# A change to a kernel

A Trainium2 kernel in Tile for eight cores. Each change is traced through the code before it is run; then its result is given, and at the end why.

## The inputs

From the reference program:

~~~python
kernel_name = 'mk_adj_ffn_d1_adj_r2_e00a68'
~~~

The reference program's inputs, by name, type and shape, before any split over the cores:

~~~text
x: bfloat16 [10000, 128]
adj: bfloat16 [10000, 10000]
L0_gnn_item_feat: bfloat16 [10000, 128]
L0_gnn_W_item: bfloat16 [128, 128]
L0_gnn_b_item: bfloat16 [128]
L0_gnn_W_user: bfloat16 [128, 128]
L0_gnn_b_user: bfloat16 [128]
L0_ffn_gate_w: bfloat16 [128, 8]
L0_ffn_gate_b: bfloat16 [8]
L0_ffn_w1: bfloat16 [8, 128, 512]
L0_ffn_b1: bfloat16 [8, 512]
L0_ffn_w2: bfloat16 [8, 512, 128]
L0_ffn_b2: bfloat16 [8, 128]
~~~

## The kernel

This version passes the check below.

~~~python
import heapq
import concourse.bass as bass
from concourse import mybir
DT = mybir.dt
ACTF = mybir.ActivationFunctionType
OP = mybir.AluOpType
AX = mybir.AxisListType
ET = mybir.EngineType
BF, F32, U32, I32 = DT.bfloat16, DT.float32, DT.uint32, DT.int32
N, D, F, E = 10000, 128, 512, 8
CAP = 1563
Q = 2496
NB = 39
REM = N - 4 * Q
NCH = 10
NP = 3
PB = NB // NP
FMAX = 3.4028234663852886e38
BATCHES = ((0, 1, 2, 3), (4, 5, 6, 7))
DENSE = (8, 9)
NA = 8
W = 2 * D + 2
def input_shard_spec():
    return {}
def rows_of(k):
    return (1024 * k, 128) if k < 9 else (9216, 98)
def kernel(tc, ins, outs):
    nc = tc.nc
    adj = ins["adj"]
    feat = ins["L0_gnn_item_feat"]
    x = ins["x"]
    out = outs[0]
    pid = nc.sync.snap(nc.sync.partition_id())
    base128 = nc.sync.snap(pid * 128)
    base98 = nc.sync.snap(pid * 98)
    apid = nc.scalar.snap(nc.scalar.partition_id())
    abase128 = nc.scalar.snap(apid * 128)
    abase98 = nc.scalar.snap(apid * 98)
    def row_slice(k, lo=0, n=None):
        b, r = rows_of(k)
        return bass.ds((base128 if k < 9 else base98) + (b + lo), r if n is None else n)
    with (
        tc.sbuf_pool(name="const", bufs=1) as cp,
        tc.sbuf_pool(name="nat", bufs=7) as natp,
        tc.sbuf_pool(name="tt", bufs=3) as ttp,
        tc.sbuf_pool(name="work", bufs=2) as wp,
        tc.psum_pool(name="acc", bufs=2) as accp,
        tc.psum_pool(name="f1", bufs=2) as f1p,
        tc.psum_pool(name="y", bufs=1) as yp,
        tc.psum_pool(name="yd", bufs=1) as ydp,
        tc.psum_pool(name="tp", bufs=2) as tpp,
        tc.manual_schedule(engines={ET.PE, ET.DVE, ET.Activation, ET.SP}),
    ):
        fn = cp.tile([128, NB, W], BF, name="fn")
        nc.gpsimd.memset(fn[:, :, 0:1], 1.0)
        nc.gpsimd.memset(fn[:, :, W - 1 : W], 1.0)
        def load_f(i):
            b0, b1 = i * PB, (i + 1) * PB
            for a in range(4):
                src = feat[a * Q : (a + 1) * Q, :].rearrange("(b q e) k -> q b (e k)", q=32, e=2)
                (nc.scalar if a % 2 else nc.sync).dma_start(
                    out=fn[32 * a : 32 * a + 32, b0:b1, 1 : W - 1], in_=src[:, b0:b1]
                )
        nats = {}
        def load_nat(i):
            k, p = divmod(i, NP)
            t = natp.tile([128, 4, PB * 64], BF, name="nat")
            nats[i] = t
            if k == 9:
                nc.gpsimd.memset(t[:, 3].bitcast(U32), 0)
            for a in range(4):
                cols = slice(a * Q + p * PB * 64, a * Q + (p + 1) * PB * 64)
                P = slice(32 * a, 32 * a + 32)
                if k < 9:
                    nc.sync.dma_start(
                        out=t[P], in_=adj[row_slice(k), cols].rearrange("(g s) c -> s g c", s=32)
                    )
                else:
                    nc.sync.dma_start(
                        out=t[P, 0:3], in_=adj[row_slice(k, 0, 96), cols].rearrange("(g s) c -> s g c", s=32)
                    )
                    nc.sync.dma_start(out=t[32 * a : 32 * a + 2, 3], in_=adj[row_slice(k, 96, 2), cols])
        xin = cp.tile([128, NCH, D], BF, name="xin")
        rem = cp.tile([128, NCH, REM], BF, name="rem")
        nc.gpsimd.memset(xin[:, 9], 0.0)
        nc.gpsimd.memset(rem[:, 9], 0.0)
        wi = cp.tile([128, 128], BF, name="wi")
        wu = cp.tile([128, 128], BF, name="wu")
        frem = cp.tile([REM, W // 2 + 1], BF, name="frem")
        nc.gpsimd.memset(frem[:], 0.0)
        nc.gpsimd.memset(frem[:, 0:1], 1.0)
        nc.gpsimd.dma_start(out=frem[:, 1 : D + 1], in_=feat[4 * Q : N, :])
        nc.gpsimd.dma_start(out=wu[:], in_=ins["L0_gnn_W_user"][:, :])
        nc.gpsimd.dma_start(out=wi[:], in_=ins["L0_gnn_W_item"][:, :])
        load_f(0)
        load_nat(0)
        nc.scalar.dma_start(
            out=xin[:, 0:9],
            in_=x[0:9216, :].rearrange("(k c p) d -> (c p) k d", c=8, p=128)[bass.ds(abase128, 128)],
        )
        nc.scalar.dma_start(out=xin[:98, 9], in_=x[bass.ds(abase98 + 9216, 98), :])
        load_f(1)
        load_nat(1)
        load_f(2)
        nc.scalar.dma_start(
            out=rem[:, 0:9],
            in_=adj[0:9216, 4 * Q : N].rearrange("(k c p) d -> (c p) k d", c=8, p=128)[bass.ds(abase128, 128)],
        )
        nc.scalar.dma_start(out=rem[:98, 9], in_=adj[bass.ds(abase98 + 9216, 98), 4 * Q : N])
        load_nat(2)
        bias3_h = cp.tile([3, D], BF, name="bias3_h")
        nc.gpsimd.dma_start(out=bias3_h[0:2], in_=ins["L0_gnn_b_item"][:].partition_broadcast(2))
        nc.gpsimd.dma_start(out=bias3_h[2:3], in_=ins["L0_gnn_b_user"][:].unsqueeze(0))
        gw_h = cp.tile([128, E], BF, name="gw_h")
        nc.gpsimd.dma_start(out=gw_h[:], in_=ins["L0_ffn_gate_w"][:, :])
        gb_h = cp.tile([1, E], BF, name="gb_h")
        nc.gpsimd.dma_start(out=gb_h[:], in_=ins["L0_ffn_gate_b"][:].unsqueeze(0))
        b1_h = cp.tile([128, E, 4], BF, name="b1_h")
        nc.gpsimd.dma_start(out=b1_h[:], in_=ins["L0_ffn_b1"].rearrange("e (p c) -> p e c", c=4))
        b2_h = cp.tile([E, D], BF, name="b2_h")
        nc.gpsimd.dma_start(out=b2_h[:], in_=ins["L0_ffn_b2"][:, :])
        b2r = cp.tile([1, E, D], BF, name="b2r")
        nc.gpsimd.dma_start(out=b2r[:].rearrange("p e d -> p (e d)"), in_=ins["L0_ffn_b2"].rearrange("e d -> (e d)").unsqueeze(0))
        w1 = cp.tile([128, E, F], BF, name="w1")
        w2 = cp.tile([128, E, 4, D], BF, name="w2")
        def load_w(h):
            es = slice(4 * h, 4 * h + 4)
            nc.sync.dma_start(out=w1[:, es], in_=ins["L0_ffn_w1"][es].rearrange("e d f -> d e f"))
            nc.sync.dma_start(
                out=w2[:, es].rearrange("p e c d -> p e (c d)"),
                in_=ins["L0_ffn_w2"][es].rearrange("e (p c) d -> p e (c d)", c=4),
            )
        onesf = cp.tile([128, 128], F32, name="onesf")
        nc.gpsimd.memset(onesf[:], 1.0)
        idf = cp.tile([128, 128], F32, name="idf")
        nc.gpsimd.affine_select(idf[:], onesf[:], pattern=[[1, 128]], compare_op=OP.is_equal, fill=0.0, base=0, channel_multiplier=-1)
        idb = cp.tile([128, 128], BF, name="idb")
        nc.gpsimd.tensor_copy(idb[:], idf[:])
        zrow = cp.tile([1, W // 2 + 1], BF, name="zrow")
        nc.gpsimd.memset(zrow[:], 0.0)
        mhalf = cp.tile([128, 1], F32, name="mhalf")
        nc.gpsimd.memset(mhalf[:], -0.5)
        tri = cp.tile([128, 128], BF, name="tri")
        nc.gpsimd.affine_select(tri[:], onesf[:], pattern=[[1, 128]], compare_op=OP.is_ge, fill=0.0, base=0, channel_multiplier=-1)
        oneb = cp.tile([128, 128], BF, name="oneb")
        nc.gpsimd.memset(oneb[:], 1.0)
        ioti = cp.tile([128, 512], I32, name="ioti")
        nc.gpsimd.iota(ioti[:], pattern=[[1, 512]], base=0, channel_multiplier=0)
        iot = cp.tile([128, E], F32, name="iot")
        nc.gpsimd.tensor_copy(iot[:], ioti[:, 0:E])
        iot16 = cp.tile([128, 512], DT.float16, name="iot16")
        nc.gpsimd.tensor_copy(iot16[:], ioti[:])
        bias3 = cp.tile([3, D], F32, name="bias3")
        nc.gpsimd.tensor_copy(bias3[:], bias3_h[:])
        gw = cp.tile([128, E], F32, name="gw")
        nc.gpsimd.tensor_copy(gw[:], gw_h[:])
        gb = cp.tile([1, E], F32, name="gb")
        nc.gpsimd.tensor_copy(gb[:], gb_h[:])
        b1 = cp.tile([128, E, 4], F32, name="b1")
        nc.gpsimd.tensor_copy(b1[:], b1_h[:])
        xsT = cp.tile([128, 1024], BF, name="xsT")
        nc.gpsimd.memset(xsT[:], 0.0)
        xsE = cp.tile([128, E, 512], BF, name="xsE")
        ysT = cp.tile([128, 1024], BF, name="ysT")
        nc.gpsimd.memset(ysT[:], 0.0)
        rsT = cp.tile([3, 2, 128], F32, name="rsT")
        nc.gpsimd.memset(rsT[:], 1.0)
        KE = NA * E
        eqm = cp.tile([KE, E], F32, name="eqm")
        nc.gpsimd.memset(eqm[:], 0.0)
        for k in range(NA):
            nc.gpsimd.affine_select(eqm[:], eqm[:], pattern=[[-1, E]], compare_op=OP.not_equal, fill=1.0, base=-E * k, channel_multiplier=1)
        ltm = cp.tile([KE, NA + 1], F32, name="ltm")
        nc.gpsimd.affine_select(ltm[:], onesf[:KE, : NA + 1], pattern=[[E, NA + 1]], compare_op=OP.is_gt, fill=0.0, base=0, channel_multiplier=-1)
        eqk = cp.tile([KE, NA + 1], F32, name="eqk")
        nc.gpsimd.affine_select(eqk[:], onesf[:KE, : NA + 1], pattern=[[E, NA + 1]], compare_op=OP.is_gt, fill=0.0, base=E, channel_multiplier=-1)
        nc.gpsimd.tensor_tensor(eqk[:], eqk[:], ltm[:], op=OP.subtract)
        mlt = cp.tile([KE, NA + 1, E], F32, name="mlt")
        meq = cp.tile([KE, NA + 1, E], F32, name="meq")
        for dst, src in ((mlt, ltm), (meq, eqk)):
            nc.gpsimd.tensor_tensor(
                dst[:], src[:].unsqueeze(2).to_broadcast([KE, NA + 1, E]),
                eqm[:].unsqueeze(1).to_broadcast([KE, NA + 1, E]), op=OP.mult,
            )
        mk = cp.tile([KE, 16], F32, name="mk")
        nc.gpsimd.memset(mk[:, 0:8], 1.0)
        nc.gpsimd.memset(mk[:, 8:16], 0.0)
        ppid = nc.gpsimd.snap(nc.gpsimd.partition_id())
        mpid = cp.tile([KE, 8], F32, name="mpid")
        nc.gpsimd.tensor_copy(mpid[:], mk[:, bass.ds(8 - ppid, 8)])
        tr = nc.tensor.transpose
        flip = [0]
        def evac(dst, src):
            flip[0] ^= 1
            if flip[0]:
                nc.vector.tensor_copy(dst, src)
            else:
                nc.scalar.copy(dst, src)
        wiT = cp.tile([128, 128], F32, name="wiT")
        wuT = cp.tile([128, 128], BF, name="wuT")
        b2T = cp.tile([128, E], F32, name="b2T")
        def weights_gen():
            pw = tpp.tile([128, 1024], BF, name="tp")
            tr(pw[:, 0:128], wi[:], idb[:])
            tr(pw[:, 128:256], wu[:], idb[:])
            tr(pw[:, 256 : 256 + E], b2_h[:], idb[:E, :E])
            nc.scalar.copy(wiT[:], pw[:, 0:128])
            nc.scalar.copy(wuT[:], pw[:, 128:256])
            nc.scalar.copy(b2T[:], pw[:, 256 : 256 + E])
            yield 1
        xhT = cp.tile([128, NCH, 128], BF, name="xhT")
        remT = cp.tile([REM, NCH, 128], BF, name="remT")
        def ln_stats(src):
            st = wp.tile([128, 6], F32, name="st")
            nc.vector.bn_stats(st[:], src)
            mv = wp.tile([128, 2], F32, name="mv", bufs=4)
            nc.vector.bn_aggr(mv[:], st[:])
            rs = wp.tile([128, 1], F32, name="rs", bufs=4)
            nc.gpsimd.tensor_scalar(rs[:], mv[:, 1:2], 1e-5, None, op0=OP.add)
            nc.gpsimd.tensor_tensor(rs[:], rs[:], mhalf[:], op=OP.pow)
            return mv, rs
        xst = cp.tile([128, NCH, 2], F32, name="xst")
        xrs = cp.tile([128, NCH], F32, name="xrs")
        def stats_gen():
            for k in range(NCH):
                st = wp.tile([128, 6], F32, name="st")
                nc.vector.bn_stats(st[:], xin[:, k])
                nc.vector.bn_aggr(xst[:, k], st[:])
                use(dve=0.28)
                yield 0.5
            nc.gpsimd.tensor_scalar(xrs[:], xst[:, :, 1], 1e-5, None, op0=OP.add)
            nc.gpsimd.tensor_tensor(xrs[:], xrs[:], mhalf[:].to_broadcast([128, NCH]), op=OP.pow)
            for k in range(NCH):
                start(prep_gen(k), ("prep", k), 1.0 + 2.0 * k)
        def prep_gen(k):
            xh = wp.tile([128, D], BF, name="xh")
            nc.gpsimd.tensor_scalar(xh[:], xin[:, k], xst[:, k, 0:1], xrs[:, k : k + 1], op0=OP.subtract, op1=OP.mult)
            yield 1.5
            pt = tpp.tile([128, 1024], BF, name="tp")
            tr(pt[:, 0:128], xh[:], idb[:])
            tr(pt[:REM, 128:256], rem[:, k], idb[:])
            nc.scalar.copy(xhT[:, k], pt[:, 0:128])
            nc.scalar.copy(remT[:, k], pt[:REM, 128:256])
            use(pe=0.2)
        x1 = cp.tile([128, NCH, D], F32, name="x1")
        z = cp.tile([128, NCH, D], F32, name="z")
        xnb = cp.tile([128, NA, D], BF, name="xnb")
        oh = cp.tile([128, 2, NCH, E], BF, name="oh")
        ohu = cp.tile([128, len(DENSE), E], U32, name="ohu")
        prb = cp.tile([128, NCH], F32, name="prb")
        rank = cp.tile([128, NCH], F32, name="rank")
        nc.gpsimd.memset(oh[:, 0, 9], 0.0)
        accs = {}
        tts, tend, prog = {}, {}, [0]
        def transpose_gen():
            for i in range(NI):
                while prog[0] < i - 2:
                    yield 0.3
                for half in range(2):
                    while max(arr[i], dve_free[0]) > now[0]:
                        yield max(arr[i], dve_free[0]) - now[0]
                    if half == 0:
                        tts[i] = ttp.tile([128, PB, 4, 32], U32, name="tt")
                    b = slice(0, 7) if half == 0 else slice(7, PB)
                    nc.vector.transpose(
                        out=tts[i][:, b], in_=nats[i][:].bitcast(U32).rearrange("p g (b w) -> p b g w", w=32)[:, b]
                    )
                    use(dve=0.95)
                    tend[i, half] = dve_free[0] + 0.15
                if i + NBUF < NI:
                    load_nat(i + NBUF)
                if i in (1, 3):
                    load_w(i // 2)
        def main_gen():
            for i in range(NI):
                k, p = divmod(i, NP)
                prog[0] = i
                for b in range(PB):
                    while (i, b // 7) not in tend or max(tend[i, b // 7], pe_free[0]) > now[0]:
                        yield max(tend.get((i, b // 7), now[0] + 0.2), pe_free[0]) - now[0]
                    if b == 0:
                        ttb = tts[i][:].bitcast(BF).rearrange("p b g (s e) -> p b (g s) e", e=2)
                        if p == 0:
                            accs[k] = accp.tile([128, W // 2 + 1], F32, name="acc")
                            nc.tensor.matmul(accs[k][:], lhsT=zrow[:, 0:128], rhs=zrow[:], start=True, stop=False)
                    for e in range(2):
                        nc.tensor.matmul(
                            accs[k][:, e : e + D + 1], lhsT=ttb[:, b, :, e],
                            rhs=fn[:, p * PB + b, e * (D + 1) : (e + 1) * (D + 1)], start=False, stop=False,
                        )
                    use(pe=0.135)
                if p == NP - 1:
                    start(post_gen(k), ("post", k), 0.2)
        def post_gen(k):
            r = rows_of(k)[1]
            nc.tensor.matmul(accs[k][:], lhsT=remT[:, k], rhs=frem[:], start=False, stop=True)
            ag = wp.tile([128, W // 2 + 1], F32, name="ag")
            nc.scalar.copy(ag[:], accs[k][:])
            yield 0.9
            pa = tpp.tile([128, 256], F32, name="tp")
            tr(pa[0:2, 128:256], ag[:, 0 : D + 2 : D + 1], idf[:])
            tr(pa[:, 0:128], ag[:, 1 : D + 1], idf[:])
            nc.scalar.copy(rsT[0:2, k % 2], pa[0:2, 128:256])
            agT = wp.tile([128, 128], F32, name="agT")
            nc.scalar.copy(agT[:], pa[:, 0:128])
            use(pe=0.3)
            yield 1.1
            px = tpp.tile([128, 128], F32, name="tp")
            nc.tensor.matmul(px[:], lhsT=xhT[:, k], rhs=wuT[:], start=True, stop=False)
            nc.tensor.matmul(px[:], lhsT=rsT[:, k % 2], rhs=bias3[:], start=False, stop=False)
            nc.tensor.matmul(px[:], lhsT=agT[:], rhs=wiT[:], start=False, stop=True)
            use(pe=0.45)
            yield 0.7
            nc.vector.scalar_tensor_tensor(x1[:, k], px[:], 0.0, xin[:, k], op0=OP.max, op1=OP.add)
            mv, rs = ln_stats(x1[:, k])
            use(dve=0.5)
            yield 1.9
            xn = wp.tile([128, D], F32, name="xn")
            nc.vector.tensor_scalar(xn[:], x1[:, k], mv[:, 0:1], rs[:], op0=OP.subtract, op1=OP.mult)
            if k < NA:
                nc.gpsimd.tensor_copy(xnb[:, k], xn[:])
            use(dve=0.26)
            yield 0.8
            pn = tpp.tile([128, 128], F32, name="tp")
            tr(pn[:], xn[:], idf[:])
            xnT = wp.tile([128, 128], F32, name="xnT")
            nc.scalar.copy(xnT[:], pn[:])
            if k in DENSE:
                xnTb = wp.tile([128, 128], BF, name="xnTb")
                nc.scalar.copy(xnTb[:], pn[:])
                waiting.append((dense_gen(k, xnTb), ("dense", k)))
                next_dense()
            use(pe=0.12)
            yield 0.9
            pl = tpp.tile([128, 512], F32, name="tp")
            nc.tensor.matmul(pl[:, 0:E], lhsT=xnT[:], rhs=gw[:], start=True, stop=False)
            nc.tensor.matmul(pl[:, 0:E], lhsT=onesf[0:1, :], rhs=gb[:], start=False, stop=True)
            lg = wp.tile([128, E], F32, name="lg")
            nc.scalar.copy(lg[:], pl[:, 0:E])
            use(pe=0.05)
            yield 0.6
            mx = wp.tile([128, 8], F32, name="mx")
            nc.vector.max(mx[:], lg[:])
            ix = wp.tile([128, 8], U32, name="ix")
            nc.vector.max_index(ix[:], mx[:], lg[:])
            ixf = wp.tile([128, 1], F32, name="ixf")
            nc.vector.tensor_copy(ixf[:], ix[:, 0:1])
            nc.vector.tensor_scalar(oh[:r, 0, k], iot[:r, 0:E], ixf[:r], None, op0=OP.is_equal)
            if k in DENSE:
                nc.vector.tensor_scalar(ohu[:, k - NA], iot[:, 0:E], ixf[:], None, op0=OP.is_equal)
            else:
                nc.vector.tensor_scalar(oh[:r, 1, k], iot[:r, 0:E], ixf[:r], None, op0=OP.is_gt)
            ng = wp.tile([128, 1], F32, name="ng")
            nc.gpsimd.tensor_scalar(ng[:], mx[:, 0:1], -1.0, None, op0=OP.mult)
            ex = wp.tile([128, E], F32, name="ex")
            se = wp.tile([128, 1], F32, name="se")
            use(dve=0.6)
            yield 1.3
            nc.scalar.activation(ex[:], lg[:], ACTF.Exp, bias=ng[:], accum_out=se[:])
            yield 0.3
            pc = tpp.tile([128, 512], F32, name="tp")
            nc.tensor.matmul(pc[:, 0:E], lhsT=tri[:], rhs=oh[:, 0, k], start=True, stop=True)
            yield 0.6
            junk = wp.tile([128, E], F32, name="junk")
            nc.vector.scalar_tensor_tensor(
                junk[:], pc[:, 0:E], 1.0, oh[:, 0, k], op0=OP.mult, op1=OP.mult, accum_out=rank[:, k : k + 1]
            )
            nc.vector.reciprocal(prb[:, k : k + 1], se[:])
        def nan_to_num(dst, yb):
            fin = wp.tile([128, D], U32, name="fin")
            nc.vector.tensor_scalar(fin[:], yb, 0.0, 0.0, op0=OP.mult, op1=OP.is_equal)
            t1 = wp.tile([128, D], F32, name="t1")
            nc.gpsimd.tensor_scalar(t1[:], yb, FMAX, 1e4, op0=OP.is_gt, op1=OP.mult)
            t2 = wp.tile([128, D], F32, name="t2")
            nc.gpsimd.tensor_scalar(t2[:], yb, -FMAX, -1e4, op0=OP.is_lt, op1=OP.mult)
            nc.gpsimd.tensor_tensor(dst, t1[:], t2[:], op=OP.add)
            return fin
        def dense_gen(k, xnTb):
            last = k == NCH - 1
            hids, pys = {}, {}
            ysel = wp.tile([128, D], F32, name="ysel")
            nc.vector.memset(ysel[:], 0.0)
            def ff1(e):
                hids[e] = wp.tile([128, 4, 128], BF, name="hidd", bufs=4)
                p1 = f1p.tile([128, 512], F32, name="f1")
                for c in range(4):
                    nc.tensor.matmul(p1[:, 128 * c : 128 * c + 128], lhsT=w1[:, e, c::4], rhs=xnTb[:], start=True, stop=True)
                for c in range(4):
                    src = p1[:, 128 * c : 128 * c + 128]
                    if e % 2 if last else e % 4 == 3:
                        nc.vector.tensor_scalar(hids[e][:, c], src, b1[:, e, c : c + 1], 0.0, op0=OP.add, op1=OP.max)
                    else:
                        nc.scalar.activation(hids[e][:, c], src, ACTF.Relu, bias=b1[:, e, c : c + 1])
            def ff2(e):
                if e % 4 == 0:
                    pys[e // 4] = ydp.tile([128, 512], F32, name="yd")
                    nc.tensor.matmul(
                        pys[e // 4][:], lhsT=oneb[0:1, :], rhs=b2r[:, e : e + 4].rearrange("p e d -> p (e d)"),
                        start=True, stop=False,
                    )
                py = pys[e // 4][:, D * (e % 4) : D * (e % 4) + D]
                for c in range(4):
                    nc.tensor.matmul(py, lhsT=hids[e][:, c], rhs=w2[:, e, c], start=False, stop=(e % 4 == 3 and c == 3))
            def select(h):
                for e in range(4 * h, 4 * h + 4):
                    nc.vector.copy_predicated(
                        ysel[:], ohu[:, k - NA, e : e + 1].to_broadcast([128, D]), pys[h][:, D * (e % 4) : D * (e % 4) + D]
                    )
            for e in range(E + 2):
                if e < E:
                    ff1(e)
                    use(pe=0.27)
                    yield 0.6
                if e >= 2:
                    ff2(e - 2)
                    use(pe=0.27)
                    yield 0.6
                if e == 5:
                    select(0)
            select(1)
            use(dve=0.8)
            yb = wp.tile([128, D], F32, name="yb")
            nc.vector.tensor_scalar(yb[:], ysel[:], prb[:, k : k + 1], None, op0=OP.mult)
            fin = nan_to_num(z[:, k], yb[:])
            use(dve=0.4)
            yield 2.5
            nc.vector.copy_predicated(z[:, k], fin[:], yb[:])
        def batch_gen(bi_):
            ks = BATCHES[bi_]
            nt = len(ks)
            ceng = nc.gpsimd
            T = 128 * nt
            run = wp.tile([128, 4, E], BF, name="run")
            tot = wp.tile([128, 2, E], BF, name="tot")
            nc.gpsimd.tensor_tensor(tot[:], oh[:, :, ks[0]], oh[:, :, ks[1]], op=OP.add)
            for k in ks[2:]:
                nc.gpsimd.tensor_tensor(tot[:], tot[:], oh[:, :, k], op=OP.add)
            nc.gpsimd.tensor_copy(run[:, 0], tot[:, 1])
            for i in range(1, nt):
                nc.gpsimd.tensor_tensor(run[:, i], run[:, i - 1], oh[:, 0, ks[i - 1]], op=OP.add)
            yield 1.5
            ps = tpp.tile([128, 512], F32, name="tp")
            nc.tensor.matmul(ps[:, 0 : 2 * E], lhsT=oneb[:], rhs=tot[:].rearrange("p h e -> p (h e)"), start=True, stop=True)
            nc.tensor.matmul(
                ps[:, 64 : 64 + nt * E], lhsT=oneb[:], rhs=run[:, 0:nt].rearrange("p i e -> p (i e)"),
                start=True, stop=True,
            )
            use(pe=0.1)
            yield 0.7
            reg_i = wp.tile([1, 2 * E], I32, name="reg_i")
            nc.vector.tensor_scalar(reg_i[:, 0:E], ps[0:1, 0:E], 1.0, None, op0=OP.max)
            nc.vector.tensor_copy(reg_i[:, E : 2 * E], ps[0:1, E : 2 * E])
            slot = wp.tile([128, 4], F32, name="slot")
            for i, k in enumerate(ks):
                junk = wp.tile([128, E], F32, name="junk")
                nc.vector.scalar_tensor_tensor(
                    junk[:], ps[:, 64 + i * E : 64 + (i + 1) * E], 1.0, oh[:, 0, k],
                    op0=OP.mult, op1=OP.mult, accum_out=slot[:, i : i + 1],
                )
            nc.vector.tensor_tensor(slot[:, 0:nt], slot[:, 0:nt], rank[:, ks[0] : ks[0] + nt], op=OP.add)
            nc.vector.tensor_scalar(slot[:, 0:nt], slot[:, 0:nt], -1.0, None, op0=OP.add)
            perm = wp.tile([128, 4, 512], BF, name="perm", bufs=1)
            for i in range(nt):
                nc.gpsimd.tensor_scalar(perm[:, i, 0:T], iot16[:, 0:T], slot[:, i : i + 1], None, op0=OP.is_equal)
            use(dve=0.8)
            yield 1.5
            why = "counts and prefix counts of at most 512 tokens"
            _, wid = nc.values_load_multi_w_load_instructions(
                reg_i[:, 0:E], engines=[ET.PE, ET.Activation], min_val=1, max_val=512, skip_runtime_bounds_check_because=why
            )
            _, base = nc.values_load_multi_w_load_instructions(
                reg_i[:, E : 2 * E], engines=[ceng.engine], min_val=0, max_val=512, skip_runtime_bounds_check_because=why
            )
            wreg, areg = [], []
            for e in range(E):
                pr_ = nc.tensor.shape_register(8 * bi_ + e)
                nc.tensor.move_shape([pr_], [[(1, wid[e])]])
                ar_ = nc.scalar.shape_register(8 * bi_ + e)
                nc.scalar.move_shape([ar_], [[(1, wid[e])]])
                wreg.append(pr_)
                areg.append(ar_)
            use(pe=2.5)
            yield 3.5
            pd = f1p.tile([128, 512], F32, name="f1")
            for i, k in enumerate(ks):
                nc.tensor.matmul(pd[:, 0:T], lhsT=xnb[:, k], rhs=perm[:, i, 0:T], start=(i == 0), stop=(i == nt - 1))
            nc.scalar.copy(xsT[:, 0:T], pd[:, 0:T])
            for e in range(E):
                ceng.tensor_copy(xsE[:, e], xsT[:, bass.ds(base[e], 512)])
            use(pe=1.0)
            yield 1.0
            permT = wp.tile([128, 4, 4, 128], BF, name="permT", bufs=1)
            for j in range(nt):
                pt = tpp.tile([128, 1024], BF, name="tp")
                for i in range(nt):
                    tr(pt[:, 128 * i : 128 * i + 128], perm[:, i, 128 * j : 128 * j + 128], idb[:])
                nc.scalar.copy(permT[:, j, 0:nt].rearrange("p i t -> p (i t)"), pt[:, 0:T])
                use(pe=0.3)
                yield 0.8
            hids = {}
            pys = {}
            def ff1(e, c):
                if c == 0:
                    hids[e] = wp.tile([128, 4, 512], BF, name="hid")
                p1 = f1p.tile([128, 512], F32, name="f1")
                nc.tensor.matmul(
                    p1[:].shape_from_register(wreg[e]), lhsT=w1[:, e, c::4],
                    rhs=xsE[:, e].shape_from_register(wreg[e]), start=True, stop=True,
                )
                nc.scalar.activation(
                    hids[e][:, c].shape_from_register(areg[e]), p1[:].shape_from_register(areg[e]),
                    ACTF.Relu, bias=b1[:, e, c : c + 1],
                )
            def ff2(e, c):
                if c == 0:
                    pys[e] = yp.tile([128, 512], F32, name="y")
                nc.tensor.matmul(
                    pys[e][:].shape_from_register(wreg[e]), lhsT=w2[:, e, c],
                    rhs=hids[e][:, c].shape_from_register(wreg[e]), start=(c == 0), stop=(c == 3),
                )
                if c == 3:
                    nc.scalar.activation(
                        xsE[:, e].shape_from_register(areg[e]),
                        pys[e][:].shape_from_register(areg[e]), ACTF.Identity, bias=b2T[:, e : e + 1],
                    )
                    ceng.tensor_copy(ysT[:, bass.ds(base[e], 512)], xsE[:, e])
            for e in range(E + 1):
                for c in range(4):
                    if e < E:
                        ff1(e, c)
                    if e > 0:
                        ff2(e - 1, c)
                    use(pe=0.08)
                    yield 0.42
            yield 2.0
            ys = wp.tile([128, 4, D], BF, name="ys", bufs=1)
            pt = tpp.tile([128, 1024], BF, name="tp")
            for j in range(nt):
                tr(pt[:, 128 * j : 128 * j + 128], ysT[:, 128 * j : 128 * j + 128], idb[:])
            nc.scalar.copy(ys[:, 0:nt].rearrange("p j d -> p (j d)"), pt[:, 0:T])
            use(pe=0.3)
            yield 1.0
            for i, k in enumerate(ks):
                po = tpp.tile([128, 512], F32, name="tp")
                for j in range(nt):
                    nc.tensor.matmul(po[:, 0:D], lhsT=permT[:, j, i], rhs=ys[:, j], start=(j == 0), stop=(j == nt - 1))
                yb = wp.tile([128, D], F32, name="yb")
                nc.scalar.activation(yb[:], po[:, 0:D], ACTF.Copy, scale=prb[:, k : k + 1])
                use(pe=0.3)
                yield 0.8
                fin = nan_to_num(z[:, k], yb[:])
                use(dve=0.15)
                yield 2.5
                nc.vector.copy_predicated(z[:, k], fin[:], yb[:])
                use(dve=0.2)
                yield 0.1
        pos = cp.tile([128, NCH], F32, name="pos")
        mine = cp.tile([128, NCH, D], BF, name="mine")
        basA = cp.tile([128, NA + 1, E], F32, name="basA")
        def positions(k0, n):
            q = n * E
            ncol = n + 1 if k0 == 0 else n
            pq = tpp.tile([128, 512], F32, name="tp")
            nc.tensor.matmul(pq[:q, 0:1], lhsT=oh[:, 0, k0 : k0 + n].rearrange("p k e -> p (k e)"), rhs=oneb[:, 0:1], start=True, stop=True)
            cnt = wp.tile([KE, 1], F32, name="cnt")
            nc.scalar.copy(cnt[:q], pq[:q, 0:1])
            allc = cp.tile([q, 8, 1], F32, name=f"allc{k0}")
            with tc.collective(replica_groups=[list(range(8))], shared_outs=[allc[:]], sems=1) as cc:
                (recv,) = cc.sems
                cc.remote_dma_broadcast_einops(allc[:], cnt[:q], remote_sem=recv, repeat="R p f -> S p R f")
                cc.wait_inc(recv, 16, acquire=[allc[:]])
            yield 6.0
            tl = wp.tile([KE, 2], F32, name="tl")
            junk = wp.tile([KE, 8], F32, name="junk8")
            al = allc[:].rearrange("p c f -> p (c f)")
            nc.vector.tensor_reduce(tl[:q, 0:1], al, axis=AX.X, op=OP.add)
            nc.vector.scalar_tensor_tensor(junk[:q], al, 1.0, mpid[:q], op0=OP.mult, op1=OP.mult, accum_out=tl[:q, 1:2])
            R = wp.tile([KE, NA + 1, E], F32, name="R")
            nc.vector.tensor_scalar(R[:q, :ncol], mlt[:q, :ncol], tl[:q, 0:1], None, op0=OP.mult)
            nc.vector.scalar_tensor_tensor(R[:q, :ncol], meq[:q, :ncol], tl[:q, 1:2], R[:q, :ncol], op0=OP.mult, op1=OP.add)
            yield 0.8
            pb = tpp.tile([128, 512], F32, name="tp")
            nc.tensor.matmul(
                pb[:, 0 : ncol * E], lhsT=onesf[:q, :], rhs=R[:q, :ncol].rearrange("p k e -> p (k e)"), start=True, stop=True
            )
            yield 0.5
            bs = basA if k0 == 0 else wp.tile([128, NCH - NA, E], F32, name="bsB", bufs=1)
            pbv = pb[:, 0 : ncol * E].rearrange("p (k e) -> p k e", e=E)
            if k0 == 0:
                nc.vector.tensor_copy(bs[:], pbv)
            else:
                nc.vector.tensor_tensor(bs[:], pbv, basA[:, NA : NA + 1].to_broadcast([128, n, E]), op=OP.add)
            ohs = wp.tile([128, NA, E], F32, name="ohs", bufs=1)
            ks = slice(k0, k0 + n)
            nc.vector.tensor_tensor(ohs[:, :n], oh[:, 0, ks], bs[:, :n], op=OP.mult)
            nc.vector.tensor_reduce(pos[:, ks], ohs[:, :n], axis=AX.X, op=OP.add)
            nc.vector.tensor_tensor(pos[:, ks], pos[:, ks], rank[:, ks], op=OP.add)
            nc.vector.tensor_scalar(pos[:, ks], pos[:, ks], float(CAP), None, op0=OP.is_le)
            use(dve=0.5)
            yield 0.1
        def finish_gen(ks):
            for k in ks:
                nc.vector.scalar_tensor_tensor(mine[:, k], z[:, k], pos[:, k : k + 1], x1[:, k], op0=OP.mult, op1=OP.add)
                use(dve=0.26)
                yield 0.1
        def send(k0, n):
            every = cp.tile([128, 8, n, D], BF, name=f"every{k0}")
            with tc.collective(replica_groups=[list(range(8))], shared_outs=[every[:]], sems=1) as cc:
                (recv,) = cc.sems
                cc.remote_dma_broadcast_einops(
                    every[:].rearrange("p c k d -> p c (k d)"), mine[:, k0 : k0 + n].rearrange("p k d -> p (k d)"),
                    remote_sem=recv, repeat="R p f -> S p R f",
                )
                cc.wait_inc(recv, 16, acquire=[every[:]])
            yield 0.1
            for k in range(k0, k0 + n):
                b, r = rows_of(k)
                (nc.sync if k % 2 else nc.scalar).dma_start(
                    out=out[b : b + 8 * r, :].rearrange("(c p) d -> p c d", p=r), in_=every[:r, :, k - k0]
                )
        NI = NCH * NP
        NBUF = 7
        now, pe_free, dve_free = [0.0], [0.0], [0.0]
        heap, flags, seq = [], set(), [0]
        def use(pe=0.0, dve=0.0):
            if pe:
                pe_free[0] = max(pe_free[0], now[0]) + pe
            if dve:
                dve_free[0] = max(dve_free[0], now[0]) + dve
        def push(t, g, tag):
            seq[0] += 1
            heapq.heappush(heap, (t, seq[0], g, tag))
        def start(g, tag, delay=0.1):
            push(now[0] + delay, g, tag)
        waiting, dense_on = [], [False]
        def next_dense():
            if waiting and not dense_on[0]:
                dense_on[0] = True
                start(*waiting.pop(0), 0.8)
        def done(tag):
            flags.add(tag)
            kind, n = tag
            if kind == "dense":
                dense_on[0] = False
                next_dense()
            if kind == "post":
                for b_, ks in enumerate(BATCHES):
                    if n == ks[-1]:
                        start(batch_gen(b_), ("batch", b_))
                if n == NA - 1:
                    start(positions(0, NA), ("pos", 0))
                if n == NCH - 1:
                    start(positions(NA, NCH - NA), ("pos", 1))
            for b_, ks in enumerate(BATCHES):
                if {("batch", b_), ("pos", 0)} <= flags and ("fin0", b_) not in flags:
                    flags.add(("fin0", b_))
                    start(finish_gen(ks), ("fin", b_))
                if {("fin", b_), ("main", 0)} <= flags and ("send0", b_) not in flags:
                    flags.add(("send0", b_))
                    start(send(ks[0], len(ks)), ("sent", b_))
            if {("pos", 1)} | {("dense", k) for k in DENSE} <= flags and "fin1" not in flags:
                flags.add("fin1")
                start(finish_gen(DENSE), ("fin", "dense"))
            if tag == ("fin", "dense"):
                start(send(NA, NCH - NA), ("sent", "dense"))
        for i in range(3, NBUF):
            load_nat(i)
        arr, t = {}, 4.6
        for i in range(NI):
            t += 2.6 + (2.55 if i < 3 else 0.0) + {1: 2.1, 9: 3.2, 11: 3.2}.get(i, 0.0)
            arr[i] = t
        start(weights_gen(), ("weights", 0), 9.0)
        start(stats_gen(), ("stats", 0), 12.0)
        start(transpose_gen(), ("transpose", 0))
        start(main_gen(), ("main", 0))
        while heap:
            now[0], _, g, tag = heapq.heappop(heap)
            try:
                push(now[0] + max(next(g) or 0.0, 0.01), g, tag)
            except StopIteration:
                done(tag)
~~~

## The check

Each version is built for the chip and then run in the instruction-level simulator with its race detector on. The run must end, and the outputs must be finite and agree with the reference within bounds. A version can fail by a data race, a semaphore race, a deadlock, NaN or inf, wrong values, a read of memory that it has not written, or a refusal by the build. The simulator fills memory that was never written with NaN and refuses most reads of bytes that still belong to an earlier tile. Tile gives a tile its slot at its first write; tiles of one tag take their slots in the order in which the code first writes them, while other ready work may be reordered; a deadlock over slots is found when the kernel is built. The race detector takes semaphore waits and drains, with what follows from them, as order. Queue order serves between TensorE's matmuls and transposes, except in the row-tile case below; on another engine it does not order a compute instruction's write after an earlier compute instruction's read, whatever the distance. It also counts as data races, when nothing orders them, two engines on one PSUM bank and 32-partition quadrant, reads included; two matmuls from different row tiles of one tiling mode into one bank and quadrant; and two Pool instructions in which different Q7 cores both read or both write the same 16 partitions, the cores being counted from each operand's start partition. A wait on an engine's compute instruction covers its earlier compute instructions. Most reads of SBUF or PSUM bytes last written under another tensor's name are refused, padding included.

## Change 1, to the kernel above

~~~diff
--- before.py
+++ after.py
@@ -260,6 +260,7 @@
                     while max(arr[i], dve_free[0]) > now[0]:
                         yield max(arr[i], dve_free[0]) - now[0]
                     if half == 0:
+                        log.append((i, now[0], pe_free[0]))
                         tts[i] = ttp.tile([128, PB, 4, 32], U32, name="tt")
                     b = slice(0, 7) if half == 0 else slice(7, PB)
                     nc.vector.transpose(
@@ -290,13 +291,13 @@
                         )
                     use(pe=0.135)
                 if p == NP - 1:
-                    start(post_gen(k), ("post", k), 0.2)
+                    start(post_gen(k), ("post", k), 0.2 + lag())
         def post_gen(k):
             r = rows_of(k)[1]
             nc.tensor.matmul(accs[k][:], lhsT=remT[:, k], rhs=frem[:], start=False, stop=True)
             ag = wp.tile([128, W // 2 + 1], F32, name="ag")
             nc.scalar.copy(ag[:], accs[k][:])
-            yield 0.9
+            yield 0.9 + lag()
             pa = tpp.tile([128, 256], F32, name="tp")
             tr(pa[0:2, 128:256], ag[:, 0 : D + 2 : D + 1], idf[:])
             tr(pa[:, 0:128], ag[:, 1 : D + 1], idf[:])
@@ -304,23 +305,23 @@
             agT = wp.tile([128, 128], F32, name="agT")
             nc.scalar.copy(agT[:], pa[:, 0:128])
             use(pe=0.3)
-            yield 1.1
+            yield 1.1 + lag()
             px = tpp.tile([128, 128], F32, name="tp")
             nc.tensor.matmul(px[:], lhsT=xhT[:, k], rhs=wuT[:], start=True, stop=False)
             nc.tensor.matmul(px[:], lhsT=rsT[:, k % 2], rhs=bias3[:], start=False, stop=False)
             nc.tensor.matmul(px[:], lhsT=agT[:], rhs=wiT[:], start=False, stop=True)
             use(pe=0.45)
-            yield 0.7
+            yield 0.7 + lag()
             nc.vector.scalar_tensor_tensor(x1[:, k], px[:], 0.0, xin[:, k], op0=OP.max, op1=OP.add)
             mv, rs = ln_stats(x1[:, k])
             use(dve=0.5)
-            yield 1.9
+            yield 1.9 + lag()
             xn = wp.tile([128, D], F32, name="xn")
             nc.vector.tensor_scalar(xn[:], x1[:, k], mv[:, 0:1], rs[:], op0=OP.subtract, op1=OP.mult)
             if k < NA:
                 nc.gpsimd.tensor_copy(xnb[:, k], xn[:])
             use(dve=0.26)
-            yield 0.8
+            yield 0.8 + lag()
             pn = tpp.tile([128, 128], F32, name="tp")
             tr(pn[:], xn[:], idf[:])
             xnT = wp.tile([128, 128], F32, name="xnT")
@@ -331,14 +332,14 @@
                 waiting.append((dense_gen(k, xnTb), ("dense", k)))
                 next_dense()
             use(pe=0.12)
-            yield 0.9
+            yield 0.9 + lag()
             pl = tpp.tile([128, 512], F32, name="tp")
             nc.tensor.matmul(pl[:, 0:E], lhsT=xnT[:], rhs=gw[:], start=True, stop=False)
             nc.tensor.matmul(pl[:, 0:E], lhsT=onesf[0:1, :], rhs=gb[:], start=False, stop=True)
             lg = wp.tile([128, E], F32, name="lg")
             nc.scalar.copy(lg[:], pl[:, 0:E])
             use(pe=0.05)
-            yield 0.6
+            yield 0.6 + lag()
             mx = wp.tile([128, 8], F32, name="mx")
             nc.vector.max(mx[:], lg[:])
             ix = wp.tile([128, 8], U32, name="ix")
@@ -355,12 +356,12 @@
             ex = wp.tile([128, E], F32, name="ex")
             se = wp.tile([128, 1], F32, name="se")
             use(dve=0.6)
-            yield 1.3
+            yield 1.3 + lag()
             nc.scalar.activation(ex[:], lg[:], ACTF.Exp, bias=ng[:], accum_out=se[:])
-            yield 0.3
+            yield 0.3 + lag()
             pc = tpp.tile([128, 512], F32, name="tp")
             nc.tensor.matmul(pc[:, 0:E], lhsT=tri[:], rhs=oh[:, 0, k], start=True, stop=True)
-            yield 0.6
+            yield 0.6 + lag()
             junk = wp.tile([128, E], F32, name="junk")
             nc.vector.scalar_tensor_tensor(
                 junk[:], pc[:, 0:E], 1.0, oh[:, 0, k], op0=OP.mult, op1=OP.mult, accum_out=rank[:, k : k + 1]
@@ -438,7 +439,7 @@
             nc.gpsimd.tensor_copy(run[:, 0], tot[:, 1])
             for i in range(1, nt):
                 nc.gpsimd.tensor_tensor(run[:, i], run[:, i - 1], oh[:, 0, ks[i - 1]], op=OP.add)
-            yield 1.5
+            yield 1.5 + lag()
             ps = tpp.tile([128, 512], F32, name="tp")
             nc.tensor.matmul(ps[:, 0 : 2 * E], lhsT=oneb[:], rhs=tot[:].rearrange("p h e -> p (h e)"), start=True, stop=True)
             nc.tensor.matmul(
@@ -446,7 +447,7 @@
                 start=True, stop=True,
             )
             use(pe=0.1)
-            yield 0.7
+            yield 0.7 + lag()
             reg_i = wp.tile([1, 2 * E], I32, name="reg_i")
             nc.vector.tensor_scalar(reg_i[:, 0:E], ps[0:1, 0:E], 1.0, None, op0=OP.max)
             nc.vector.tensor_copy(reg_i[:, E : 2 * E], ps[0:1, E : 2 * E])
@@ -461,9 +462,9 @@
             nc.vector.tensor_scalar(slot[:, 0:nt], slot[:, 0:nt], -1.0, None, op0=OP.add)
             perm = wp.tile([128, 4, 512], BF, name="perm", bufs=1)
             for i in range(nt):
-                nc.gpsimd.tensor_scalar(perm[:, i, 0:T], iot16[:, 0:T], slot[:, i : i + 1], None, op0=OP.is_equal)
-            use(dve=0.8)
-            yield 1.5
+                nc.vector.tensor_scalar(perm[:, i, 0:T], iot16[:, 0:T], slot[:, i : i + 1], None, op0=OP.is_equal)
+            use(dve=2.2)
+            yield 2.0 + lag()
             why = "counts and prefix counts of at most 512 tokens"
             _, wid = nc.values_load_multi_w_load_instructions(
                 reg_i[:, 0:E], engines=[ET.PE, ET.Activation], min_val=1, max_val=512, skip_runtime_bounds_check_because=why
@@ -480,7 +481,7 @@
                 wreg.append(pr_)
                 areg.append(ar_)
             use(pe=2.5)
-            yield 3.5
+            yield 3.5 + lag()
             pd = f1p.tile([128, 512], F32, name="f1")
             for i, k in enumerate(ks):
                 nc.tensor.matmul(pd[:, 0:T], lhsT=xnb[:, k], rhs=perm[:, i, 0:T], start=(i == 0), stop=(i == nt - 1))
@@ -488,7 +489,7 @@
             for e in range(E):
                 ceng.tensor_copy(xsE[:, e], xsT[:, bass.ds(base[e], 512)])
             use(pe=1.0)
-            yield 1.0
+            yield 1.0 + lag()
             permT = wp.tile([128, 4, 4, 128], BF, name="permT", bufs=1)
             for j in range(nt):
                 pt = tpp.tile([128, 1024], BF, name="tp")
@@ -496,7 +497,7 @@
                     tr(pt[:, 128 * i : 128 * i + 128], perm[:, i, 128 * j : 128 * j + 128], idb[:])
                 nc.scalar.copy(permT[:, j, 0:nt].rearrange("p i t -> p (i t)"), pt[:, 0:T])
                 use(pe=0.3)
-                yield 0.8
+                yield 0.8 + lag()
             hids = {}
             pys = {}
             def ff1(e, c):
@@ -532,14 +533,14 @@
                         ff2(e - 1, c)
                     use(pe=0.08)
                     yield 0.42
-            yield 2.0
+            yield 2.0 + lag()
             ys = wp.tile([128, 4, D], BF, name="ys", bufs=1)
             pt = tpp.tile([128, 1024], BF, name="tp")
             for j in range(nt):
                 tr(pt[:, 128 * j : 128 * j + 128], ysT[:, 128 * j : 128 * j + 128], idb[:])
             nc.scalar.copy(ys[:, 0:nt].rearrange("p j d -> p (j d)"), pt[:, 0:T])
             use(pe=0.3)
-            yield 1.0
+            yield 1.0 + lag()
             for i, k in enumerate(ks):
                 po = tpp.tile([128, 512], F32, name="tp")
                 for j in range(nt):
@@ -547,10 +548,10 @@
                 yb = wp.tile([128, D], F32, name="yb")
                 nc.scalar.activation(yb[:], po[:, 0:D], ACTF.Copy, scale=prb[:, k : k + 1])
                 use(pe=0.3)
-                yield 0.8
+                yield 0.8 + lag()
                 fin = nan_to_num(z[:, k], yb[:])
                 use(dve=0.15)
-                yield 2.5
+                yield 2.5 + lag()
                 nc.vector.copy_predicated(z[:, k], fin[:], yb[:])
                 use(dve=0.2)
                 yield 0.1
@@ -621,12 +622,15 @@
         NI = NCH * NP
         NBUF = 7
         now, pe_free, dve_free = [0.0], [0.0], [0.0]
+        log = []
         heap, flags, seq = [], set(), [0]
         def use(pe=0.0, dve=0.0):
             if pe:
                 pe_free[0] = max(pe_free[0], now[0]) + pe
             if dve:
                 dve_free[0] = max(dve_free[0], now[0]) + dve
+        def lag():
+            return 0.2 if ("main", 0) in flags else 1.6
         def push(t, g, tag):
             seq[0] += 1
             heapq.heappush(heap, (t, seq[0], g, tag))
@@ -679,3 +683,4 @@
                 push(now[0] + max(next(g) or 0.0, 0.01), g, tag)
             except StopIteration:
                 done(tag)
+        print("LOG", " ".join(f"{i}:{t:.1f}/{p:.1f}" for i, t, p in log), now[0])
~~~

### Trace

1. Hunks in order.
- `log.append(...)` in `transpose_gen`, `log = []` and the final `print`: Python lists only, no instruction.
- `post_gen`: the start delay and all ten yields gain `lag()`. This alters the trace position of everything touching `acc`, `tp`, `ag`, `lg`, `x1`, `oh`, `rank`.
- `batch_gen`: every yield gains `lag()` except the 0.42 in the ff loop and the last 0.1. This moves `ps`, `perm`, `xsT`, `xsE`, `permT`, `ys`, `po`.
- The `perm` writer goes from `nc.gpsimd` to `nc.vector`; use is 2.2 and the yield is 2.0 + lag.
- `def lag()`: 0.2 once `("main", 0)` is in `flags`, else 1.6.

2. New names. `log`, `lag` and `flags` are bound in `kernel` before the `while heap` loop runs any generator, so the closures find them. `log` holds `(i, now[0], pe_free[0])`, three floats or ints, which the print unpacks. This closes.

3. Is the new DVE instruction legal? `iot16` is fp16 in SBUF, `slot[:, i:i+1]` is a [128,1] fp32 pointer scalar, and the output is bf16 in SBUF, all starting at partition 0. The Trainium skill's VectorE page lets a pointer scalar be read at its own dtype, and a one-source `tensor_scalar` may take a 2-port mode. `slot` is written on DVE just before, and Tile inserts the needed wait. Values 0 to 511 are exact in fp16. Legal.

4. What does the order of yields decide? `tc.manual_schedule(engines={ET.PE, ET.DVE, ET.Activation, ET.SP})` puts PE, DVE and ACT in trace order, and the heap of times sets that order. So the times must be worked out.
`arr`: i=0 9.75, i=1 17.0, i=2 22.15, i=5 29.95, i=8 37.75, i=9 43.55, i=11 51.95, then 2.6 each: i=23 83.15, i=29 98.75.
For one i, half 0 is ready at arr+1.1 and half 1 at arr+2.05. The last of 13 steps of 0.135 is near arr+2.73. So main for k=3 ends near 54.7, k=7 near 85.9, and k=9 near 101.5, where lag drops to 0.2.

5. Post length. The old one is 0.2 + 9.1 = 9.3. The new one during main is 1.8 + 9.1 + 10×1.6 = 26.9, with a new post every 7.8, so three to four overlap. Do the two-slot `wp` tags survive? `lg` lives from its copy to the Exp: 2.2 + 2.9 = 5.1, under 7.8. `se` lives 4.1, `xn` 2.4, `ag` 2.5. `acc` k is read 1.8 after main k ends, well before `acc` k+2 is opened. These close with at most two live.

6. Do `tp` tiles held over a yield pile up? `px` of post k is held from main end + 7.0 to + 9.3, and `pc` from + 24.7 to + 26.9. Modulo 7.8 these are 7.0 to 1.5 and 1.3 to 3.5, overlapping for about 0.2. The other tp writes of a post fall at 4.3 (`pa`), 7.4 (`pn`) and 2.1 (`pl`), outside that overlap. The margin is thin, but no third live tile appears in the steady part.

7. Batch 0. `done` starts it when post 3 ends: 54.7 + 26.9 + 0.1 = 81.7. Then `ps` 84.8, `perm` 87.1, register loads 90.7, `pd` 95.8, `permT` j=0 98.4, j=1 100.8, j=2 103.2 (its yield was taken before 101.5), j=3 104.2, ff loop from 105.2. The loop is 36 × 0.42 = 15.1, ending at 120.3; `ys` comes at 122.5; `po` for i=0 at 123.7 and then every 3.8, the last at 135.1.

8. Batch 1. Post 7 starts at 87.7, `pa` 90.2, `px` 92.9, x1 95.2, `xn` 98.7, `pn` 101.1, `pl` 103.6; then the short lag: `max` 104.4, Exp 105.9, `pc` 106.4, end 107.2. Batch 1 starts at 107.3: `ps` 109.0, `perm` 109.9, registers 112.1, `pd` 115.8, `permT` j=0 at 117.0.

9. Is the single `perm` slot (`bufs=1`) free for batch 1's DVE write at 109.9? Batch 0's last readers are the transposes of j=3 at 104.2, which precede it on PE. This one is in order.

10. The single `permT` slot: `permT = wp.tile([128, 4, 4, 128], BF, name="permT", bufs=1)`. Batch 1 first writes its tile at 117.0 on ACT: `nc.scalar.copy(permT[:, j, 0:nt]...)`. Batch 0's tile is still to be read by `nc.tensor.matmul(po[:, 0:D], lhsT=permT[:, j, i], rhs=ys[:, j], ...)` at 123.7 to 135.1. So the ACT copy waits for those PE matmuls. They read `ys`, written by `nc.scalar.copy(ys[:, 0:nt]..., pt[:, 0:T])` at 122.5, on ACT, behind the waiting copy. ACT is in trace order, and the Trainium skill calls the ScalarE queue strict FIFO. Also behind it are the remaining Relu and Identity activations of batch 0 (up to 120.3) that feed `ysT`. The cycle is: permT(1) copy → po(0) matmuls → ys(0) copy → permT(1) copy on the ACT queue.

11. Could timing error undo it? The gap is 5.5. If main ended 5 later, batch 0's `ys` would move to about 125 and batch 1's `permT` to about 120, leaving the order the same. DVE or PE use directly delays only main and transposes, not the batch steps' own yields. The printed before-version, by the same reckoning, has `ys` of batch 0 near 92.6 and batch 1's `permT` near 103.5: the right way round. The lag stretches batch 0 before main ends (1.6 each) while batch 1 runs with 0.2, and that brings them together.

12. A second fault: `xsE` is one const tile. Batch 1's `ceng.tensor_copy(xsE[:, e], ...)` is traced at 115.8. Batch 0's ff loop is then at step 25, e=6, c=1, so `ff1(7, c)` of batch 0 comes later in the trace and would read batch 1's tokens, and batch 0's later Identity writes would overwrite batch 1's inputs. If the cycle were absent, values would be wrong. This one needs a run to show.

13. Weighing. The slot cycle over `permT` is met at build, before any value exists; it rests on the fixed ACT order and a 5.5 gap. The `xsE` mix is met only in the simulator. The forecast is a deadlock over the `permT` slot, with wrong values as the next candidate.

Verdict before the run: it deadlocks (chance of passing: 5 in 100).

### Result

The version deadlocked.

~~~text
concourse.bass_interp.DeadlockException: Deadlock detected!
Tile permT_2528 (needed by I-2534, InstTensorCopy from kernel.py::498) is waiting for a slot of tag 'permT' (without tag= or offset=, a tile's tag is its name) of pool 'work' (bufs=1); all of that tag's slots are held by permT_1839.
Tile y_2545 (needed by I-2546, InstMatmult from kernel.py::518) is waiting for a slot of tag 'y' (without tag= or offset=, a tile's tag is its name) of pool 'y' (bufs=1); all of that tag's slots are held by y_2510.
If the tiles on a line above must be live at the same time, raise bufs= for their tag or give some of them another tag.
Core 0, ins I-2541, InstActivation from kernel.py::511 deadlocked waiting for instruction I-2534, InstTensorCopy from kernel.py::498 to start in instruction I-2541
Core 0, ins I-2543, InstActivation from kernel.py::523 deadlocked waiting for instruction I-2541, InstActivation from kernel.py::511 to start in instruction I-2543
Core 0, ins I-2544, InstTensorCopy from kernel.py::527 deadlocked waiting for instruction I-2543, InstActivation from kernel.py::523 to complete in instruction I-2544
Core 0, ins I-2560, InstMatmult from kernel.py::518 deadlocked waiting for instruction I-2546, InstMatmult from kernel.py::518 to start in instruction I-2560
Core 0, ins I-2562, InstMatmult from kernel.py::497 deadlocked waiting for instruction I-2560, InstMatmult from kernel.py::518 to start in instruction I-2562
Core 0, ins I-2563, InstMatmult from kernel.py::497 deadlocked waiting for instruction I-2562, InstMatmult from kernel.py::497 to start in instruction I-2563
Core 0, ins I-2564, InstMatmult from kernel.py::497 deadlocked waiting for instruction I-2562, InstMatmult from kernel.py::497 to start in instruction I-2564
Core 0, ins I-2565, InstMatmult from kernel.py::497 deadlocked waiting for instruction I-2562, InstMatmult 
~~~

## Trying a fix

Steps 10 and 12 found it: permT_2528's copy I-2534 (line 498) needs the slot of permT_1839, and I-2541 and I-2543 queue behind it; y_2545 is likely downstream. Here batch 1 is made to wait for the whole of batch 0, since a second permT slot leaves xsE mixed.

~~~diff
--- before.py
+++ after.py
@@ -429,4 +429,6 @@
         def batch_gen(bi_):
             ks = BATCHES[bi_]
+            while bi_ and ("batch", bi_ - 1) not in flags:
+                yield 0.3
             nt = len(ks)
             ceng = nc.gpsimd
~~~

Batch 1 polls before it has written any tile, and starts near 139, after batch 0's last `po` and select. So `permT`, `xsE`, `xsT` and `ysT` pass in order, and both the lag and the DVE `perm` stay. Batch 0 still overlaps the dense tiles and `positions`: at most two `tp` tiles and two `yb` tiles are live there. The new risk is a collective order with the dense send before send 0, the same on every core; it looks small. Chance of passing: 88 in 100.

The patched version passed the check.

The pass confirms that holding batch 1 back clears the deadlock; the patched version was not run on a chip. The patch cures the fault, with more order than needed: the count, `perm` and register steps of batch 1 lose their overlap with batch 0 as well. The wait could stand lower, before `pd`, ahead of the `xsE` write; no run tested that. No run tested the `xsE` mix of step 12 alone either.

## Why change 1 failed

The deciding rule is the single slot of `permT`, with PE and ACT kept in trace order by `tc.manual_schedule`; the cycle in the message also passes through the single slot of `y`. It comes from the code and the message. The same lines stand in the passing kernel, where the timing protected them: batch 0's ff loop and its `ys` copy (near 92.6) were traced before batch 1's `permT` (near 103.5).

On a chip. The build stops while the instructions are being ordered, so no program exists and nothing reaches a chip.

The trace in hindsight. The forecast was right. Step 10 decided it: batch 1's `permT` copy sits on ACT ahead of batch 0 activations. Its chain through `ys` also holds, but the message closes earlier, through the Identity and the single `y` slot; the step did mention those activations. Step 6 is false in "no third live tile appears": it left out batch 0's `ps`. By the trace's own times `ps` lives 84.8 to 87.1, `px` of k=6 lives 85.1 to 87.4, and `pn` of k=5 is written at 85.5, a third. The printed slot waits name only `permT` and `y`. Step 12's `xsE` overlap never reached a run of values; the patched version lacks it, since batch 1 starts after batch 0 ends.

To carry over. When a change to yields or start times moves the trace order under manual scheduling, check each tag, whatever its `bufs`, for a first write landing before the last read of the earlier tile whose slot it takes, and follow what queues behind that write on the same engine.
